# A change to a kernel

A Trainium2 kernel in raw Bass. Each change is traced through the code before it is run; then its result is given, and at the end why.

## The inputs

From the reference program:

~~~python
kernel_name = 'mk_vit_tower_postln_d1_tok_img768_r4_0dd60a'
~~~

The reference program's inputs, by name, type and shape:

~~~text
x: float32 [64, 224, 224, 3]
L0_tok_W: float32 [768, 192]
L0_tok_b: float32 [192]
L0_tok_class_token: float32 [192]
L0_tok_pos_emb: float32 [197, 192]
L0_attn_w_attn: float32 [192, 576]
L0_attn_b_attn: float32 [576]
L0_attn_w_proj: float32 [192, 192]
L0_attn_b_proj: float32 [192]
L0_ffn_Wg: float32 [192, 8]
L0_ffn_W1: float32 [8, 192, 1024]
L0_ffn_W2: float32 [8, 512, 192]
~~~

## The kernel

This version passes the check below. Parts that the changes do not touch are left out, as marked.

~~~python
from contextlib import ExitStack
import concourse.bass as bass
from concourse import mybir
F32 = mybir.dt.float32
F32R = mybir.dt.float32r
F16 = mybir.dt.float16
BF16 = mybir.dt.bfloat16
I32 = mybir.dt.int32
U32 = mybir.dt.uint32
ALU = mybir.AluOpType
ACT = mybir.ActivationFunctionType
AX = mybir.AxisListType
P = 128
B, T, C = 64, 197, 192
N = B * T
NH, HD = 12, 16
KT = 768 // P
C2 = C - P
CH = C // 2
NPAIR = B // 2
TI = T + 1
TP = 2 * TI
# ... lines 23 to 25 left out
E, K2 = 8, 2
CX = E + C
WA = 4 * C + E
# ... lines 29 to 41 left out
WCOLS = 2 * 2 * HID + HM * C
# ... lines 43 to 45 left out
VW1 = CH + NH // 2
KV = 2 * NH * VW1
ROWS_QK = 3 * 2 * HD
# ... lines 49 to 59 left out
def uses(bank, stages, before=None):
# ... lines 61 to 63 left out
def uses_before(i, bank):
    if isinstance(i, int):
        return sum(uses(bank, stages_of(n)) for n in range(i))
    return i * uses(bank, ALL) + (uses_before(FIRST, bank) - FIRST * uses(bank, ALL))
def loop(eng, first, end):
    return eng.bass.Fori(first, end, engines=[eng.engine], hint_back_edge=True)
# ... lines 70 to 77 left out
def wait(eng, sem, value):
    if not (isinstance(value, int) and value <= 0):
        eng.wait_ge(sem, value)
class Words:
    def __init__(self, eng, words):
        self.eng, self.words, self.n = eng, words, 0
    def wait(self, *waits):
        for sem, value in waits:
            wait(self.eng, sem, value)
        self.n += 1
        w = self.words
        self.eng.tensor_tensor(w[:, self.n:self.n + 1], w[:, 0:1], w[:, 0:1], ALU.add)
def is_step(n):
    return not isinstance(n, int) or 0 <= n < NSTEP
# ... lines 92 to 110 left out
        self.eng, self.sem, self.base, self.n = eng, sem, base, 0
# ... lines 112 to 118 left out
def repeat(ap, n):
    s = list(ap.shape)
    return ap.unsqueeze(1).broadcast_to([s[0], n] + s[1:])
def attention_block(nc, d):
    with ExitStack() as ctx:
        def sb(name, shape, dt):
            return ctx.enter_context(nc.sbuf_tensor(name, shape, dt))
        def sem(name):
            return ctx.enter_context(nc.semaphore(name))
        wtok_hi, wtok_lo = (sb(n, [P, KT, 2 * P], F32R) for n in ("wtok_hi", "wtok_lo"))
        wa_hi, wa_lo = sb("wa_hi", [P, 2, WA], F32R), sb("wa_lo", [P, 2, WA], F32R)
        wp, wpt = sb("wp", [CH + 1, 2, CX], F32), sb("wp_turned", [CH, 2, C], F32)
        wg, wgc = sb("wg", [CH, 2, E], F32), sb("wg_centred", [CH, 2, E], F32)
        share, bpc = sb("share", [CH, P], F32), sb("bp_columns", [CH, 2], F32)
        bps = sb("bp_wide", [CH, 2, P], F32)
        bqk, bv = sb("bqk", [P, 3], F32), sb("bv", [CH, 2], F32)
        bvs = sb("bv_columns", [CH, 2, P], F32)
        bp = sb("bp", [P, CX], F32)
        postab, biastab = sb("postab", [P, 2, TI], F32), sb("biastab", [P, 2, TI], F32)
        addend = sb("addend", [P, 2, TI], F32)
        ident = sb("ident", [P, P], F32)
        masks = sb("masks", [P, 4, P], BF16)
        identb, maskb, onesb, lowb = (masks[:, n, :] for n in range(4))
        iota8, kbase = sb("iota8", [P, E], F32), sb("kbase", [P, 4, K2], F32)
        valid, tid = sb("valid", [P, 4], F32), sb("tid", [P, 4], F32)
# ... lines 144 to 146 left out
        x = sb("x", [P, KT, TP], F32)
        x_hi, x_lo = (sb(n, [P, KT, TP], F32R) for n in ("x_hi", "x_lo"))
        ht = [sb(f"ht{n}", [P, TP], F32) for n in range(2)]
        h0_hi, h0_lo, h1 = ([sb(f"{n}_{m}", [P, TP], F32R) for m in range(2)]
                            for n in ("h0_hi", "h0_lo", "h1"))
        qk_hi = [sb(f"qk_hi{n}", [P, TP], F32R) for n in range(3)]
        qk_lo = [sb(f"qk_lo{n}", [P, TP], F32R) for n in range(3)]
        q = [sb(f"q{n}", [P, 2, 2, NH // 2, TI], F32R) for n in range(2)]
        k = [sb(f"k{n}", [P, 2, NH // 2, TI], F32R) for n in range(2)]
        vp = [sb(f"vp{n}", [P, KV], F32) for n in range(2)]
        wtok = vp[0][:, 0:KT * 2 * P].rearrange("p (a b) -> p a b", a=KT)
        raw = vp[1][:, 0:2 * WA]
        hres = [sb(f"hres{n}", [P, 4, CX], F32) for n in range(2)]
# ... lines 160 to 163 left out
        rd, rb = sb("rd", [P, 2, TI], F32), sb("rb", [CH, 2, TI], F32)
        y = [sb(f"y{n}", [CH + 1, 2, TI], F32) for n in range(2)]
        r = sb("r", [P, 4, CX], F32)
# ... lines 167 to 175 left out
        ohb, acc = sb("ohb", [P, 4, K2 * E], BF16), sb("acc", [P, 5, K2 * E], BF16)
        pos, po = sb("pos", [P, 4, K2 * E], F32), sb("po", [P, 4, K2 * E], F32)
        carry = sb("carry", [P, K2 * E], F32)
        shift = sb("shift", [P, 4], F32)
        dif, ex, den = (sb(n, [P, 4], F32) for n in ("dif", "ex", "den"))
        G = [ctx.enter_context(nc.psum_tensor(f"G{n}", [P, 512], F32)) for n in range(2)]
        Y = ctx.enter_context(nc.psum_tensor("Y", [P, 512], F32))
# ... lines 183 to 190 stand in the diff
        drained = [sem("general0_drained"), sem("general1_drained")]
        s_x, s_xhi, s_xlo = sem("x_loaded"), sem("x_hi_part"), sem("x_split")
        s_ef, s_ed = sem("embedded"), sem("embedding_drained")
        s_hhi, s_hlo, s_qkhi = sem("h_hi_part"), sem("h_split"), sem("qk_hi_part")
        s_qkw = [sem("qk_stored0"), sem("qk_stored1")]
        s_qkr = [[sem(f"qk_spread{im}_{n}") for n in range(2)] for im in range(2)]
        s_s, s_m = sem("scores_full"), sem("max_ready")
# ... lines 198 to 200 left out
        s_yc, s_rd, s_ym = sem("y_copied"), sem("reciprocal_ready"), sem("y_ready")
        s_rb = [sem("reciprocal_spread0"), sem("reciprocal_spread1")]
        s_d3 = sem("vector_step3")
        s_var, s_rstd = sem("variance_ready"), sem("rstd_ready")
        s_dif, s_ex = sem("gate_difference"), sem("gate_exp")
        s_shift = sem("mean_shift")
        s_x1, s_slot = sem("x1_ready"), sem("slots_ready")
# ... lines 208 to 216 stand in the diff
            return Banks(i, stages_of(i) if isinstance(i, int) else ALL, full, drained)
        def score_step(s):
            idx = (s - LAG) % STEPS
            return idx // 6, idx % 6, 2 if s < LAG else 1
        def value_step(s):
            idx = (s - LAG_PV) % STEPS
            return idx // 6, idx % 6, 3 if s < 0 else 2 if s < LAG_PV else 1
        def parity(par, back):
            return par if back % 2 == 0 else 1 - par
# ... lines 226 to 236 stand in the diff
            def store_qk(g, par, t):
                g.wait_drained(sp, f"QK{t}")
                for n, src in enumerate((qk_hi, qk_lo)):
                    dst = d["qk"][par, n, :, t * P:(t + 1) * P, :].rearrange("m p c -> p m c")
                    sp.dma_start(dst, src[t][:].bitcast(F32).rearrange("p (m c) -> p m c", m=2))\
                        .then_inc(s_qkw[par], 16)
            def spread_q(par, im):
                for b in range(2):
                    for c, hl in enumerate((0, 0, 1)):
                        row = 2 * HD * c + HD * b
                        src = d["qk"][par, hl, im, b * C // 2:(b + 1) * C // 2, :]
                        sp.dma_start(q[par][row:row + HD, im, b].bitcast(F32),
                                     src.rearrange("(p j) c -> p j c", p=HD)).then_inc(s_qkr[im][par], 16)
            def spread_k(par, im):
                for c, hl in enumerate((0, 1, 0)):
                    row = 2 * HD * c
                    src = d["qk"][par, hl, im, C:2 * C, :]
                    sp.dma_start(k[par][row:row + 2 * HD, im].bitcast(F32),
                                 src.rearrange("(p j) c -> p j c", p=2 * HD)).then_inc(s_qkr[im][par], 16)
            def body(i, turn, par, stages):
                g = body_at(i)
                for s in range(STEPS):
                    n = (i - 1) * STEPS + s
                    if 1 in stages and s in (2, 3, 5):
                        if s == 2:
                            wait(sp, s_s, (i - 1) * STEPS)
                            sp.wait_ge(s_qset, 5)
                        store_qk(g, par, (2, 3, 5).index(s))
                    if s == 8 and 4 in stages:
                        p, po_ = i - 3, 1 - par
                        sp.wait_ge(s_x1, p + 1)
                        for t, (im, hf, _, _) in enumerate(TILES):
                            at = bass.ds(p * (2 * T) + (im * T + hf * P), REAL[t])
                            src = pay[po_][0:REAL[t], t, :]
                            for dst, part in ((d["x1"][at, :], src), (d["xin"][at, 0:C], src),
                                              (d["xin"][at, C:XW], src[:, P:C])):
                                sp.dma_start(dst, part).then_inc(s_st1[po_], 16)
                    if s == 7 and 1 in stages:
                        wait(sp, s_st, (i - 2) * STEPS + 6)
                        sp.wait_ge(s_qset, 5)
                        sp.wait_ge(s_qkw[par], (turn + 1) * (QW * 16))
                        spread_q(par, 0)
                        spread_k(par, 0)
                    if s == 9 and 1 in stages:
                        wait(sp, s_st, (i - 1) * STEPS)
                        spread_q(par, 1)
                    if s == 10 and 1 in stages:
                        spread_k(par, 1)
            run_bodies(sp, body)
            for par in range(2):
                sp.wait_ge(s_st1[par], NPAIR // 2 * 12 * 16)
        @block.gpsimd
        def _(pool):
            for t, value in ((half, -0.5), (share, 1.0 / C), (blank, 0.0), (word_v, 0.0), (word_p, 0.0),
# ... lines 291 to 296 stand in the diff
            def x_rest(p, t):
                pool.wait_ge(s_xhi, p * KT + (t + 1))
                pool.tensor_tensor(x_lo[:, t], x[:, t], x_hi[:, t].bitcast(F32), ALU.subtract)\
                    .then_inc(s_xlo, 1)
            for t in range(KT):
                x_rest(0, t)
            def body(i, turn, par, stages):
                for s in range(STEPS):
                    m = (i - 1) * STEPS + (s - LAG)
                    if s == 4 and 4 in stages:
# ... lines 307 to 310 left out
                        pool.tensor_tensor(shift[:], mv[:, :, 0], rstd[:], ALU.mult).then_inc(s_shift, 1)
# ... lines 312 to 323 left out
                    if s % 3 != 2 and 5 in stages:
# ... lines 325 to 328 left out
                        pool.indirect_dma_start(
                            d["lists"][:, :],
                            bass.IndirectOffsetOnAxis(ap=slot[o][0:REAL[t], t, c:c + 1], axis=0),
                            entry[o][0:REAL[t], t, c, :], None,
                            bounds_check=NSLOT - 1, oob_is_err=False).then_inc(s_sc[o], 16)
                    if s < KT and "E" in stages:
                        x_rest(i + 1, s)
            run_bodies(pool, body)
            for par in range(2):
# ... lines 338 to 355 stand in the diff
                    m = (i - 1) * STEPS + (s - LAG)
                    if s % 3 == 2 and is_step((i - 1) * STEPS + (s - 1) - LAG_PV):
                        im, j, back = value_step(s - 1)
                        grp = j // 3
                        u = (i - back) * 4 + (im * 2 + grp)
                        wait(act, s_ym, u - 1)
                        act.wait_ge(s_pv, (i - 1) * STEPS + (s - LAG_PV))
                        act.activation(ysb[0:VW1, grp, :], Y[0:VW1, 0:TI], ACT.Copy).then_inc(s_yc, 1)
                    if is_step(m):
# ... lines 365 to 367 left out
                        act.activation(p32[b][:, :, 0:TI], ST[0][:, 0:TP].rearrange("p (h c) -> p h c", h=2),
# ... lines 369 to 372 left out
                    if s % 3 == 0 and is_step((i - 1) * STEPS + (s - 2) - LAG_PV):
# ... lines 374 to 377 left out
                        src = rd[CH:VW1, grp, :].unsqueeze(1).broadcast_to([NH // 2, HD, TI])
                        act.dma_start(rb[:, grp, :], src).then_inc(s_rb[grp], 16)
                    if s == 0 and 1 in stages:
                        if not isinstance(i, int) or i >= 2:
                            body_at(i - 1).wait_drained(act, "V3")
                        for t in range(2):
                            act.wait_ge(s_ed, i * 2 + (t + 1))
                            act.activation((h0_hi, h1)[t][par][:], ht[t][:], ACT.Copy).then_inc(s_hhi, 1)
                    for name in g.pieces(s):
                        src = G[g.bank[name]]
                        if name[:2] == "QK":
# ... lines 389 to 392 left out
                            act.activation(qk_hi[t][:], src[:, 0:TP], ACT.Identity,
                                           bias=bqk[:, t:t + 1]).then_inc(s_qkhi, 1)
                        elif name[:2] == "MX":
# ... lines 396 to 398 left out
                            act.activation(nm[im][0:NH, :], src[0:NH, 0:TI], ACT.Copy)\
                                .then_inc(drained[g.bank[name]], 1)
                            g.wait_drained(act, name)
                            dst = q[par if im else 1 - par][ROWS_QK:ROWS_QK + 1, im]
                            act.dma_start(dst.rearrange("o b j c -> o (b j) c").bitcast(F32),
                                          nm[im][0:NH, :].bitcast(F32)).then_inc(s_nmd[im], 16)
                        elif name[0] == "V":
                            t = int(name[1])
                            im, hf, _, rows = TILES[t]
                            g.wait_full(act, name)
                            if t < 2:
# ... lines 410 to 415 stand in the diff
                                           ACT.Copy).then_inc(s_vc, 1)
                            if 4 in stages:
                                g.wait_drained(act, "PR1")
                            act.activation(hres[1 - par][0:rows, t, :], src[0:rows, C:C + CX], ACT.Copy)\
                                .then_inc(drained[g.bank[name]], 1)
                        elif name == "RT":
                            act.wait_ge(s_dif, i - 2)
                            act.activation(ex[:], dif[:], ACT.Exp).then_inc(s_ex, 1)
                    if s in (6, 7) and 4 in stages:
                        o = 1 - par
                        if s == 6:
                            act.wait_ge(s_shift, i - 2)
                            if not isinstance(i, int) or i >= 5:
# ... lines 429 to 431 left out
                        for t in (0, 1) if s == 6 else (2, 3):
                            ins = act.activation(pay[o][:, t, :], r[:, t, E:], ACT.Identity,
                                                 bias=shift[:, t:t + 1], scale=rstd[:, t:t + 1])
                        if s == 7:
                            ins.then_inc(s_x1, 1)
                    if s < KT and "E" in stages:
                        if s == 0:
                            act.wait_ge(s_ef, (i + 1) * 2)
                            act.wait_ge(s_x, (i + 2) * 16)
                        x_round(i + 1, s)
                    if s == 8 and "E" in stages and (not isinstance(i, int) or i + 2 < NPAIR):
                        act.wait_ge(s_xlo, (i + 2) * KT)
                        act.dma_start(x[:], d["xt"][i + 2]).then_inc(s_x, 16)
            run_bodies(act, body)
# ... lines 446 to 469 stand in the diff
                return mm
            def embed(p, ft, k0):
                if ft == 0:
                    pe.wait_ge(s_xlo, p * KT + (k0 + 2))
                if k0 == 0:
                    wait(pe, s_ed, p * 2 + ft)
                w = slice(ft * P, (ft + 1) * P)
                for t in (k0, k0 + 1):
                    for c, (wt, xp) in enumerate(((wtok_hi, x_hi), (wtok_lo, x_hi), (wtok_hi, x_lo))):
                        mm = pe.matmul(EB[:, 0:TP], wt[:, t, w], xp[:, t],
# ... lines 480 to 488 stand in the diff
                          start=True, stop=True)
                return pe.matmul(ST[1][0:T1, 0:2 * T1], kt[rows, im, j, P:TI], qt[rows, im, :, j, P:TI],
                                 start=True, stop=True)
            def scores(im, j, qt, kt):
                rows = slice(0, ROWS_QK)
                for b in range(2):
# ... lines 495 to 498 left out
                pe.matmul(S[0][:, 0:2 * P], identb, repeat(maskb, 2), start=False, stop=True)
                own = S[1][0:T1, 0:TP].rearrange("p (h c) -> p h c", h=2)[:, :, P:TI]
                return pe.matmul(own, identb[0:T1, 0:T1], repeat(maskb[0:T1, 0:T1], 2), start=False, stop=True)
            def values(im, j, b):
                for hh in range(2):
                    h = 2 * j + hh
                    v0 = vp[im][:, h * VW1:(h + 1) * VW1]
                    v1 = vp[im][0:T1, (NH + h) * VW1:(NH + h + 1) * VW1]
                    pe.matmul(Y[0:VW1, 0:TI], v0, p32[b][:, hh, 0:TI],
                              start=(h % 6 == 0), stop=False)
                    mm = pe.matmul(Y[0:VW1, P:TI], v1, p32[b][0:T1, hh, TI:TI + T1],
                                   start=False, stop=(h % 6 == 5))
                return mm
            def body(i, turn, par, stages):
                g = body_at(i)
                for s in range(STEPS):
# ... lines 515 to 522 left out
                    if 2 in stages:
                        if s % 6 == 0:
                            pe.wait_ge(s_qset, 5)
                            pe.wait_ge(s_qkr[s // 6][1 - par], (turn + par) * (QR * 16))
                        wait(pe, s_m, n)
                        scores(s // 6, s % 6, q[1 - par], k[1 - par]).then_inc(s_s, 1)
                    if is_step(n - LAG_PV):
                        im, j, back = value_step(s)
                        m = n - LAG_PV
# ... lines 532 to 538 stand in the diff
                    for name in g.pieces(s):
                        b = g.bank[name]
                        if name[:2] == "MX":
                            im = int(name[2])
                            pe.wait_ge(s_m, (i - 1) * STEPS + (0 if im else 6))
                            g.wait_free(pe, name)
                            pe.transpose(G[b][:, 0:P], rm[im][:, 0, :], ident[:])
                            pe.transpose(G[b][:, P:TI], rm[im][0:T1, 1, :], ident[0:T1, 0:T1])\
                                .then_inc(full[b], 1)
                        elif name[:2] == "QK":
                            t = int(name[2])
                            if t == 0:
                                pe.wait_ge(s_hlo, (i + 1) * 2)
                            g.wait_free(pe, name)
                            w = slice(t * P, (t + 1) * P)
                            five(G[b][:, 0:TP],
                                 [wa_hi[:, 0, w], wa_hi[:, 0, w], wa_lo[:, 0, w], wa_hi[:, 1, w],
# ... lines 556 to 558 left out
                        elif name[0] == "V":
# ... lines 560 to 564 left out
                            out, outv = G[b][0:rows, 0:C + CX], G[b][0:rows, 0:CX]
                            pe.matmul(out, h0_hi[hp][:, c], wa_hi[:, 0, w], start=True, stop=False)
                            pe.matmul(outv, h0_hi[hp][:, c], wa_lo[:, 0, v], start=False, stop=False)
                            pe.matmul(out, h0_lo[hp][:, c], wa_hi[:, 0, w], start=False, stop=False)
                            pe.matmul(outv, h1[hp][:, c], wa_lo[:, 1, v], start=False, stop=False)
                            pe.matmul(out, h1[hp][:, c], wa_hi[:, 1, w], start=False, stop=True)\
                                .then_inc(full[b], 1)
                        elif name[:2] == "PR":
# ... lines 573 to 575 left out
                            for hf in range(2):
                                rows, col = T1 if hf else P, hf * P
                                for f in range(2):
                                    feat = slice(0, CH + 1 - f)
                                    mm = pe.matmul(G[b][0:rows, hf * CX:(hf + 1) * CX],
                                                   y[im][feat, f, col:col + rows], wp[feat, f, :],
                                                   start=(f == 0), stop=(f == 1))
                            mm.then_inc(full[b], 1)
                        elif name == "RT":
# ... lines 585 to 587 left out
                            pe.matmul(G[b][:, 0:w], onesb, acc[:, 0:4].rearrange("p a b -> p (a b)"),
                                      start=True, stop=False)
                            pe.matmul(G[b][:, 0:w], lowb, ohb[:].rearrange("p a b -> p (a b)"),
                                      start=False, stop=True)
                            pe.matmul(G[b][:, w:w + K2 * E], onesb, acc[:, 4], start=True, stop=True)\
                                .then_inc(full[b], 1)
                    if "E" in stages and s in EMBED:
                        embed(i + 1, *EMBED[s])
# ... lines 596 to 612 stand in the diff
            dve.tensor_tensor(wgc[:], wg[:], repeat(G[0][0:CH, 0:E], 2), ALU.subtract).then_inc(s_wg, 1)
            dve.wait_ge(s_wpg, 1)
# ... lines 615 to 645 stand in the diff
                p = i - 3
                ch = Chain(dve, s_d3, p * D3)
                pb = entry[1 - par]
                for s in range(STEPS):
                    n = (i - 1) * STEPS + s
                    if 2 in stages:
                        im, j = s // 6, s % 6
# ... lines 653 to 661 left out
                        dve.tensor_reduce(rm[im][0:T1, 1, j:j + 7:6],
                                          S[1][0:T1, 0:TP].rearrange("p (h c) -> p h c", h=2),
                                          AX.X, ALU.max, negate=True).then_inc(s_m, 1)
                    if s % 3 == 2 and is_step(n - LAG_PV - 4):
# ... lines 666 to 668 left out
                        dve.tensor_tensor(y[im][0:CH, grp, :], ysb[0:CH, grp, :], rb[:, grp, :],
                                          ALU.mult).then_inc(s_ym, 1)
                    if s % 3 == 2 and is_step(n - LAG_PV - 1):
# ... lines 672 to 676 left out
                        dve.reciprocal(rd[CH:VW1, grp, :], ysb[CH:VW1, grp, :])\
                            .then_inc(s_rd, 1)
                    if s == 0 and 1 in stages:
                        dve.wait_ge(s_hhi, i * 2 + 1)
                        dve.tensor_tensor(h0_lo[par][:], ht[0][:], h0_hi[par][:].bitcast(F32), ALU.subtract)\
                            .then_inc(s_hlo, 1)
                        dve.wait_ge(s_hhi, i * 2 + 2)
                        dve.tensor_tensor(h1[par][C2:P], ht[1][C2:P], h1[par][C2:P].bitcast(F32), ALU.subtract)\
                            .then_inc(s_hlo, 1)
                    for name in g.pieces(s):
                        b = g.bank[name]
                        src = G[b]
                        if name[:2] == "QK":
                            t = int(name[2])
                            dve.wait_ge(s_qkhi, i * 3 + (t + 1))
                            dve.scalar_tensor_tensor(
                                out=qk_lo[t][:], in0=src[:, 0:TP], scalar=bqk[:, t:t + 1],
                                in1=qk_hi[t][:].bitcast(F32), op0=ALU.add, op1=ALU.subtract)\
                                .then_inc(drained[b], 1)
                        elif name[:2] == "PR":
# ... lines 697 to 701 left out
                            for hf in range(2):
                                t = 2 * im + hf
                                rows = TILES[t][3]
                                ins = dve.tensor_tensor(r[0:rows, t, :],
                                                        src[0:rows, hf * CX:(hf + 1) * CX],
                                                        hr[0:rows, t, :], ALU.add)
                            ins.then_inc(drained[b], 1)
                            if name == "PR1":
# ... lines 710 to 719 left out
                                ch.mark(dve.tensor_scalar(mv[:, :, 0], mv[:, :, 0], -1.0, None, ALU.mult))
                                dve.tensor_scalar(rstd[:], mv[:, :, 1], EPS, None, ALU.add)\
                                    .then_inc(s_var, 1)
                        elif name == "RT":
                            g.wait_full(dve, name)
                            w = 4 * K2 * E
                            ch.mark(dve.tensor_tensor(
                                pos[:], src[:, 0:w].rearrange("p (a b) -> p a b", a=4),
                                repeat(carry[:], 4), ALU.add))
                            ch.sync()
                            dve.tensor_tensor(carry[:], src[:, w:w + K2 * E], carry[:], ALU.add)\
                                .then_inc(drained[b], 1)
                            ch.mark(dve.tensor_tensor(po[:], pos[:], ohb[:], ALU.mult))
                            ch.sync()
                            ch.mark(dve.tensor_reduce(
                                rank[:], po[:].rearrange("p a (b c) -> p a b c", b=K2), AX.X, ALU.add))
                            ch.mark(dve.scalar_tensor_tensor(
                                out=sl[:], in0=idf[:], scalar=float(K2 * SEG), in1=kbase[:],
                                op0=ALU.mult, op1=ALU.add))
# ... lines 739 to 747 left out
                    if s == 7 and 4 in stages:
# ... lines 749 to 751 left out
                        ch.mark(dve.tensor_tensor(
                            oh[:], iota8[:].unsqueeze(1).unsqueeze(1).broadcast_to([P, 4, K2, E]),
                            idf[:].unsqueeze(3).broadcast_to([P, 4, K2, E]), ALU.is_equal))
                        ch.sync()
                        ch.mark(dve.tensor_tensor(
                            ohb[:], oh[:].rearrange("p a b c -> p a (b c)"),
                            valid[:].unsqueeze(2).broadcast_to([P, 4, K2 * E]), ALU.mult))
                        ch.sync()
                        for t in range(4):
                            ch.mark(dve.tensor_tensor(acc[:, t + 1], acc[:, t], ohb[:, t], ALU.add))
                            ch.sync()
                        ch.mark(dve.tensor_tensor(dif[:], top[:, :, 1], top[:, :, 0], ALU.subtract))
                        ch.sync()
                        dve.wait_ge(s_rstd, p + 1)
                        dve.tensor_tensor(dif[:], dif[:], rstd[:], ALU.mult).then_inc(s_dif, 1)
                    if s == 10 and 4 in stages:
                        o = 1 - par
                        if not isinstance(i, int) or p >= 2:
# ... lines 770 to 773 left out
                        ch.mark(dve.tensor_scalar(over[:], rank[:], float(CAP), FAR,
                                                  ALU.is_ge, ALU.mult))
                        ch.mark(dve.tensor_tensor(sl[:], sl[:], rank[:], ALU.add))
                        ch.sync()
                        ch.mark(dve.tensor_tensor(slot[o][:], sl[:], over[:], ALU.add))
                        dve.wait_ge(s_ex, p + 1)
                        ch.mark(dve.tensor_scalar(den[:], ex[:], 1.0, None, ALU.add))
                        ch.sync()
                        ch.mark(dve.reciprocal(pb[:, :, 0, 0], den[:]))
                        for c in range(K2):
                            ch.mark(dve.tensor_copy(pb[:, :, c, 1].bitcast(I32), tid[:]))
                        ch.sync()
                        ch.mark(dve.tensor_scalar(tid[:], tid[:], float(2 * T), None, ALU.add))
# ... lines 787 to 792 stand in the diff
                    embedded(i + 1, 1)
            run_bodies(dve, body)
def expert_block(nc, d):
    CPE = K2 * SEG // TILE3
    NCH = E * CPE
    NB = 8
    W1C = 2 * 2 * HID
    with ExitStack() as ctx:
        def sb(name, shape, dt):
            return ctx.enter_context(nc.sbuf_tensor(name, shape, dt))
        def sem(name):
            return ctx.enter_context(nc.semaphore(name))
        ident = sb("e_ident", [P, P], F32)
        raw = [sb(f"e_raw{n}", [P, WCOLS], F32) for n in range(2)]
# ... lines 807 to 820 left out
        XT = [ctx.enter_context(nc.psum_tensor(f"XT{n}", [P, 512], F32)) for n in range(2)]
        UP = [ctx.enter_context(nc.psum_tensor(f"UP{n}", [P, 512], F32)) for n in range(2)]
        GT = [ctx.enter_context(nc.psum_tensor(f"GT{n}", [P, 512], F32)) for n in range(2)]
        Y = [ctx.enter_context(nc.psum_tensor(f"Y{n}", [P, 512], F32)) for n in range(2)]
        s_id = sem("e_ident_loaded")
        s_raw = [sem("weights0_loaded"), sem("weights1_loaded")]
        s_whi, s_wlo = sem("e_weights_hi"), sem("e_weights_split")
# ... lines 828 to 837 left out
        def row_of(cc, t):
            return bass.IndirectOffsetOnAxis(ap=entry[cc % NB][:, t, 1:2].bitcast(I32), axis=0)
# ... lines 840 to 845 left out
        def parts(j, e):
            cols, to = weight_piece(j)
            src = raw[e][:, cols]
# ... lines 849 to 853 left out
        def _(sp):
            chunk_entries = d["lists"].rearrange("(n p t) c -> n p t c", p=P, t=3)
            def load_entries(cc):
                if cc >= NB:
                    for t in range(3):
                        n = 3 * (cc - NB) + t
                        sp.wait_ge(s_out[n % 6], 16 * (n // 6 + 1))
                sp.dma_start(entry[cc % NB][:], chunk_entries[cc]).then_inc(s_entry[cc % NB], 16)
            for cc in range(4):
                load_entries(cc)
            sp.dma_start(ident[:], d["ident"]).then_inc(s_id, 16)
            for e in range(2):
                sp.dma_start(raw[e][:], d["wexp"][e]).then_inc(s_raw[e], 16)
            for cc in range(NCH):
                wait(sp, s_split, cc - 1)
# ... lines 869 to 871 left out
                if cc % CPE == 2 and x + 2 < E:
                    sp.wait_ge(s_wlo, 10 * (x + 1))
                    sp.dma_start(raw[x % 2][:], d["wexp"][x + 2]).then_inc(s_raw[x % 2], 16)
        @block.gpsimd
        def _(pool):
# ... lines 877 to 888 left out
            for j in range(10):
                src, hi, _ = parts(j, 0)
                pool.tensor_copy(hi, src).then_inc(s_whi, 1)
            def scatter(cc, t):
# ... lines 893 to 898 left out
                pool.indirect_dma_start(
                    d["x1"][:, :], row_of(cc, t), yout[q][:], None, bounds_check=N - 1, oob_is_err=False, compute_op=ALU.add)\
# ... lines 901 to 903 left out
            for cc in range(NCH):
# ... lines 905 to 910 left out
                if x < E:
# ... lines 912 to 915 left out
                    pool.tensor_copy(hi, src).then_inc(s_whi, 1)
# ... lines 917 to 925 left out
        def _(pe):
            pe.wait_ge(s_id, 16)
            def turn_rows(cc):
                pe.wait_ge(s_rows[cc % 2], 48 * (cc // 2 + 1))
                for b in range(2):
                    for t in range(3):
                        mm = pe.transpose(XT[b][:, t * P:(t + 1) * P], rows[cc % 2][:, t, b * P:(b + 1) * P],
                                          ident[:])
                mm.then_inc(s_xt, 1)
            def first(cc, m):
# ... lines 936 to 941 left out
                for bank, c in ((GT[m % 2], HID + m * P), (UP[m % 2], m * P)):
                    w = slice(c, c + P)
                    for k, (a, b) in enumerate(((w1_hi[e][:, 0, w], x0_hi[q]), (w1_hi[e][:, 0, w], x0_lo[q]),
                                                (w1_lo[e][:, 0, w], x0_hi[q]), (w1_hi[e][:, 1, w], x1[q]),
                                                (w1_lo[e][:, 1, w], x1[q]))):
                        mm = pe.matmul(bank[:, 0:TILE3], a, b[:], start=(k == 0), stop=(k == 4))
                mm.then_inc(s_ug, 1)
            def second(cc, t):
# ... lines 950 to 955 left out
                for m in range(HM):
# ... lines 957 to 963 left out
                    if m == HM - 1:
                        mm = wide()
                mm.then_inc(s_y, 1)
# ... lines 967 to 977 left out
        def _(act):
            def rows_hi(cc):
                act.wait_ge(s_xt, cc + 1)
                act.activation(x0_hi[cc % 2][:], XT[0][:, 0:TILE3], ACT.Copy).then_inc(s_xhi, 1)
                act.activation(x1[cc % 2][:], XT[1][:, 0:TILE3], ACT.Copy).then_inc(s_xhi, 1)
            def y_lo(cc, t):
                n = 3 * cc + t
                act.wait_ge(s_y, n + 1)
                act.activation(ylo[n % 2][:], Y[n % 2][:, C:2 * C], ACT.Copy,
                               scale=weight_of(cc, t)).then_inc(s_ylo, 1)
            def hidden_hi(cc, m):
                act.wait_ge(s_a, 4 * cc + m + 1)
                act.activation(a_hi[cc % 2][:, m], a32[m % 2][:], ACT.Copy).then_inc(s_ahi, 1)
# ... lines 991 to 1005 left out
        def _(dve):
            def split_piece(k, j, e):
                dve.wait_ge(s_whi, k)
                src, hi, lo = parts(j, e)
                dve.tensor_tensor(lo, src, hi.bitcast(F32), ALU.subtract).then_inc(s_wlo, 1)
            for j in range(10):
                split_piece(j + 1, j, 0)
            def rows_lo(cc):
                q = cc % 2
                dve.wait_ge(s_xhi, 2 * cc + 2)
                dve.tensor_tensor(x0_lo[q][:], XT[0][:, 0:TILE3], x0_hi[q][:].bitcast(F32), ALU.subtract)
                dve.tensor_tensor(x1[q][C2:P, :], XT[1][C2:P, 0:TILE3], x1[q][C2:P, :].bitcast(F32),
                                  ALU.subtract).then_inc(s_split, 1)
            def y_out(cc, t):
# ... lines 1020 to 1022 left out
                dve.scalar_tensor_tensor(out=yout[q][:], in0=Y[n % 2][:, 0:C], scalar=weight_of(cc, t),
                                         in1=ylo[n % 2][:], op0=ALU.mult, op1=ALU.add).then_inc(s_yout, 1)
            def hidden_lo(cc, m):
                dve.wait_ge(s_ahi, 4 * cc + m + 1)
                dve.tensor_tensor(a_lo[cc % 2][:, m], a32[m % 2][:], a_hi[cc % 2][:, m].bitcast(F32),
                                  ALU.subtract).then_inc(s_alo, 1)
            rows_lo(0)
            for cc in range(NCH):
                x = cc // CPE + 1
                for m in range(HM):
                    wait(dve, s_alo, 4 * cc + m - 1)
                    dve.wait_ge(s_gate, 4 * cc + m + 1)
                    dve.tensor_tensor(a32[m % 2][:], UP[m % 2][:, 0:TILE3], gate[m % 2][:], ALU.mult)\
# ... lines 1036 to 1047 left out
def last_block(nc, d, out):
# ... lines 1049 to 1055 left out
    with ExitStack() as ctx:
        def sb(name, shape, dt):
            return ctx.enter_context(nc.sbuf_tensor(name, shape, dt))
        def sem(name):
            return ctx.enter_context(nc.semaphore(name))
# ... lines 1061 to 1086 left out
        def _(sp):
            def body(c, turn, q, rows, t):
                wait(sp, s_o, c - (NB - 1))
                src = x_v[c] if rows == P else rest(d["x1"], 0)
                sp.dma_start(a[q][0:rows, 0:t, :], src).then_inc(s_in[q], 16)
            chunks(sp, body)
        @block.gpsimd
        def _(pool):
# ... lines 1095 to 1102 left out
            def body(c, turn, q, rows, t):
                if not isinstance(c, int) or c:
# ... lines 1105 to 1108 left out
        def _(dve):
            words = Words(dve, word_v)
            dve.wait_ge(s_half, 2)
            def turned_mean(c, q, rows, t):
                dve.wait_ge(s_rstd, c + 1)
                dve.scalar_tensor_tensor(out=shift[q][0:rows, 0:t], in0=mv[q][0:rows, 0:t, 0], scalar=-1.0,
                                         in1=rstd[q][0:rows, 0:t], op0=ALU.mult, op1=ALU.mult)\
                    .then_inc(s_shift, 1)
            def body(c, turn, q, rows, t):
# ... lines 1118 to 1121 left out
                if not isinstance(c, int) or c:
# ... lines 1123 to 1128 left out
                dve.tensor_scalar(var[q][0:rows, 0:t], mv[q][0:rows, 0:t, 1], EPS, None, ALU.add)\
# ... lines 1130 to 1133 left out
        def _(act):
            def body(c, turn, q, rows, t):
                wait(act, s_st[q], turn * 16)
                act.wait_ge(s_shift, c + 1)
                for n in range(t):
                    ins = act.activation(o[q][0:rows, n, :], a[q][0:rows, n, :], ACT.Identity,
                                         bias=shift[q][0:rows, n:n + 1], scale=rstd[q][0:rows, n:n + 1])
                ins.then_inc(s_o, 1)
                act.wait_ge(s_o, c + 1)
                dst = out_v[c] if rows == P else rest(out, 0)
                act.dma_start(dst, o[q][0:rows, 0:t, :]).then_inc(s_st[q], 16)
# ... lines 1145 to 1147 left out
def build(nc, d, out):
    d = dict(d)
    d["qk"] = nc.dram_tensor("qk_features", [2, 2, 2, 2 * C, TI], F32).ap()
# ... lines 1151 to 1156 left out
def kernel(x, L0_tok_W, L0_tok_b, L0_tok_class_token, L0_tok_pos_emb, L0_attn_w_attn,
# ... lines 1158 to 1165 left out
    px = px.reshape(KT, P, NPAIR, 2, T - 1)
    xt = np.zeros((NPAIR, P, KT, 2, TI), f32)
    xt[..., 1:T] = px.transpose(2, 1, 0, 3, 4)
    ins["xt"] = xt.reshape(NPAIR, P, KT, TP)
    twice = np.concatenate([np.arange(C), np.arange(P, C)])
    ins["wtok"] = np.asarray(L0_tok_W)[:, twice].reshape(KT, P, 2 * P).transpose(1, 0, 2)
    def feature_tiles(w):
        return np.stack([w[:P], np.concatenate([w[P:], w[P:]])], axis=1)
    def halves(w):
        return w.reshape(2, CH, -1).transpose(1, 0, 2)
# ... lines 1176 to 1179 left out
    ins["raw"] = feature_tiles(wa).reshape(P, -1)
    ins["wp"] = halves(np.asarray(L0_attn_w_proj))
    ins["wpt"] = halves(np.asarray(L0_attn_w_proj).T)
    ins["bqk"] = ba[:2 * C].reshape(3, P).T
    ins["bv"] = ba[2 * C:].reshape(2, CH).T
    bp = np.asarray(L0_attn_b_proj)
    ins["bpc"] = bp.reshape(2, CH).T
    ins["bp"] = np.broadcast_to(np.concatenate([np.zeros(E, f32), bp]), (P, CX))
# ... lines 1188 to 1191 left out
    ins["pos"] = image_columns(np.asarray(L0_tok_pos_emb))
    ins["bias"] = image_columns(np.concatenate([np.asarray(L0_tok_class_token)[None],
                                                np.broadcast_to(np.asarray(L0_tok_b), (T - 1, C))]))
    wg = np.asarray(L0_ffn_Wg)
    ins["wg"] = halves(wg)
# ... lines 1197 to 1202 left out
    ins["ident"] = np.eye(P, dtype=f32)
    ins["masks"] = np.stack([np.eye(P), np.where(n[None] > n[:, None], -1e30, 0.0), np.ones((P, P)),
                             n[:, None] < n[None]], axis=1).astype(bf16)
    ins["iota8"] = np.broadcast_to(np.arange(E, dtype=f32), (P, E))
    ins["kbase"] = np.broadcast_to(np.arange(K2, dtype=f32) * SEG, (P, 4, K2))
    ins["valid"] = np.stack([n < r for r in REAL], axis=1).astype(f32)
    ins["tid"] = np.stack([im * T + hf * P + n for im, hf, _, _ in TILES], axis=1).astype(f32)
# ... lines 1210 to 1219 left out
~~~

## The check

Each version is built for the chip and then run in the instruction-level simulator with its race detector on. The run must end, and the outputs must be finite and agree with the reference within bounds. A version can fail by a data race, a semaphore race, a deadlock, NaN or inf, wrong values, a read of memory that it has not written, or a refusal by the build. The simulator fills memory that was never written with NaN and refuses most reads of bytes that still belong to an earlier tile.

## Change 1, to the kernel above

~~~diff
--- before.py
+++ after.py
@@ -183,8 +183,9 @@
         EB = ctx.enter_context(nc.psum_tensor("EB", [P, 512], F32))
         S = [ctx.enter_context(nc.psum_tensor(f"S{n}", [P, 512], F32)) for n in range(2)]
         ST = [ctx.enter_context(nc.psum_tensor(f"ST{n}", [P, 512], F32)) for n in range(2)]
-        s_w, s_const = sem("weights_loaded"), sem("constants_ready")
+        s_tok, s_w, s_const = sem("token_weights_loaded"), sem("weights_loaded"), sem("constants_ready")
         s_whi, s_wsplit, s_set = sem("weights_hi"), sem("weights_split"), sem("buffers_set")
+        s_toksplit = sem("token_weights_split")
         s_blank, s_clear = sem("blank_ready"), sem("lists_cleared")
         s_bias, s_qset, s_vset = sem("bias_product"), sem("q_and_k_set"), sem("v_set")
         full = [sem("general0_full"), sem("general1_full")]
@@ -208,9 +209,10 @@
         s_st1 = [sem("x1_stored0"), sem("x1_stored1")]
         s_sc = [sem("rows_scattered0"), sem("rows_scattered1")]
         s_avg, s_wg, s_wpg = sem("gate_average"), sem("gate_centred"), sem("gate_folded")
-        loads = [(wpt, "wpt"), (wg, "wg"), (bpc, "bpc"), (bqk, "bqk"), (bv, "bv"), (bp, "bp"), (postab, "pos"),
-                 (biastab, "bias"), (ident, "ident"), (masks, "masks"), (iota8, "iota8"),
-                 (kbase, "kbase"), (valid, "valid"), (tid, "tid")]
+        loads = [(wpt, "wpt"), (wg, "wg"), (bpc, "bpc"), (bv, "bv"), (bp, "bp"), (postab, "pos"), (biastab, "bias")]
+        late_loads = [(bqk, "bqk"), (ident, "ident"), (masks, "masks"), (iota8, "iota8"), (kbase, "kbase"),
+                      (valid, "valid"), (tid, "tid")]
+        LOADS = 16 * (len(loads) + len(late_loads) + 2)
         SETS = 12
         QW, QR = 6, 9
         def body_at(i):
@@ -226,11 +228,10 @@
         block = ctx.enter_context(nc.Block())
         @block.sync
         def _(sp):
-            sp.dma_start(wtok, d["wtok"]).then_inc(s_w, 16)
+            sp.dma_start(wtok, d["wtok"]).then_inc(s_tok, 16)
+            sp.dma_start(x[:], d["xt"][0]).then_inc(s_x, 16)
             sp.dma_start(raw, d["raw"]).then_inc(s_w, 16)
-            sp.dma_start(x[:], d["xt"][0]).then_inc(s_x, 16)
-            sp.dma_start(wp[0:CH, :, E:], d["wp"]).then_inc(s_w, 16)
-            for dst, name in loads:
+            for dst, name in late_loads:
                 sp.dma_start(dst[:], d[name]).then_inc(s_w, 16)
             sp.wait_ge(s_xlo, KT)
             sp.dma_start(x[:], d["xt"][1]).then_inc(s_x, 16)
@@ -291,6 +292,7 @@
                              (r, 0.0), (acc, 0.0), (carry, 0.0), (entry[0], 0.0),
                              (entry[1], 0.0), (rm[0], 0.0), (rm[1], 0.0)):
                 pool.memset(t[:], value).then_inc(s_set, 1)
+            pool.memset(q[1][:].bitcast(F32), 0.0).then_inc(s_qset, 1)
             pool.wait_ge(s_set, SETS)
             words = Words(pool, word_p)
             pool.memset(blank[:, :, 1:2].bitcast(I32), FAR_ROW).then_inc(s_blank, 1)
@@ -338,18 +340,22 @@
                 pool.wait_ge(s_sc[par], NPAIR // 2 * 8 * 16)
         @block.scalar
         def _(act):
+            act.dma_start(wp[0:CH, :, E:], d["wp"]).then_inc(s_w, 16)
+            for dst, name in loads:
+                act.dma_start(dst[:], d[name]).then_inc(s_w, 16)
             act.wait_ge(s_blank, 1)
             act.dma_start(d["lists"].rearrange("(p a) c -> p (a c)", p=P),
                           blank[:].rearrange("p a c -> p (a c)")).then_inc(s_clear, 16)
-            act.wait_ge(s_w, 16 * (len(loads) + 3))
+            act.wait_ge(s_tok, 16)
             act.activation(wtok_hi[:], wtok, ACT.Copy).then_inc(s_whi, 1)
-            act.wait_ge(s_wg, 2)
-            act.activation(wa_hi[:].rearrange("p a b -> p (a b)"), raw, ACT.Copy).then_inc(s_whi, 1)
             def x_round(p, t):
                 act.activation(x_hi[:, t], x[:, t], ACT.Copy).then_inc(s_xhi, 1)
             act.wait_ge(s_x, 16)
             for t in range(KT):
                 x_round(0, t)
+            act.wait_ge(s_w, LOADS)
+            act.wait_ge(s_wg, 2)
+            act.activation(wa_hi[:].rearrange("p a b -> p (a b)"), raw, ACT.Copy).then_inc(s_whi, 1)
             def body(i, turn, par, stages):
                 g = body_at(i)
                 for s in range(STEPS):
@@ -410,6 +416,8 @@
                                 wait(act, s_pv, (i - 2) * STEPS + 6)
                             else:
                                 wait(act, s_pv, (i - 2) * STEPS + 12)
+                            if isinstance(i, int) and i == 1:
+                                act.wait_ge(s_vset, 4)
                             dst = bass.AP(vp[im], hf * NH * VW1,
                                           [[KV, rows], [6 * VW1, 2], [VW1 + HD, 6], [1, HD]])
                             act.activation(dst, src[0:rows, 0:C].rearrange("p (g h e) -> p g h e", g=2, h=6),
@@ -446,24 +454,6 @@
             act.wait_ge(s_clear, 16)
         @block.tensor
         def _(pe):
-            pe.wait_ge(s_w, 16 * (len(loads) + 3))
-            pe.wait_ge(s_set, SETS)
-            for f in range(2):
-                mm = pe.matmul(G[0][:, 0:E], share[:], wg[:, f, :], start=(f == 0), stop=(f == 1))
-            mm.then_inc(s_avg, 1)
-            pe.wait_ge(s_wg, 2)
-            for h in range(2):
-                for f in range(2):
-                    mm = pe.matmul(G[1][0:CH, h * E:(h + 1) * E], wpt[:, f, h * CH:(h + 1) * CH], wgc[:, f, :],
-                                   start=(f == 0), stop=(f == 1))
-            mm.then_inc(s_wpg, 1)
-            pe.wait_ge(s_const, 4)
-            for f in range(2):
-                pe.matmul(G[1][:, 0:CX], bvs[:, f, :], wp[0:CH, f, :], start=(f == 0), stop=False)
-            for f in range(2):
-                mm = pe.matmul(G[1][:, 0:E], bps[:, f, :], wgc[:, f, :], start=False, stop=(f == 1))
-            mm.then_inc(s_bias, 1)
-            pe.wait_ge(s_wsplit, 1)
             def five(out, lhs, rhs):
                 for n in range(5):
                     mm = pe.matmul(out, lhs[n], rhs[n], start=(n == 0), stop=(n == 4))
@@ -480,9 +470,30 @@
                                        start=(t == 0 and c == 0), stop=(t == KT - 1 and c == 2))
                 if k0 == KT - 2:
                     mm.then_inc(s_ef, 1)
-            for ft in range(2):
-                for k0 in range(0, KT, 2):
-                    embed(0, ft, k0)
+            pe.wait_ge(s_toksplit, 1)
+            for k0 in range(0, KT, 2):
+                embed(0, 0, k0)
+            pe.wait_ge(s_w, LOADS)
+            pe.wait_ge(s_set, SETS)
+            for f in range(2):
+                mm = pe.matmul(G[0][:, 0:E], share[:], wg[:, f, :], start=(f == 0), stop=(f == 1))
+            mm.then_inc(s_avg, 1)
+            embed(0, 1, 0)
+            pe.wait_ge(s_wg, 2)
+            for h in range(2):
+                for f in range(2):
+                    mm = pe.matmul(G[1][0:CH, h * E:(h + 1) * E], wpt[:, f, h * CH:(h + 1) * CH], wgc[:, f, :],
+                                   start=(f == 0), stop=(f == 1))
+            mm.then_inc(s_wpg, 1)
+            embed(0, 1, 2)
+            pe.wait_ge(s_const, 4)
+            for f in range(2):
+                pe.matmul(G[1][:, 0:CX], bvs[:, f, :], wp[0:CH, f, :], start=(f == 0), stop=False)
+            for f in range(2):
+                mm = pe.matmul(G[1][:, 0:E], bps[:, f, :], wgc[:, f, :], start=False, stop=(f == 1))
+            mm.then_inc(s_bias, 1)
+            embed(0, 1, 4)
+            pe.wait_ge(s_wsplit, 1)
             def turned_scores(im, j, qt, kt):
                 rows = slice(0, ROWS_QK + 1)
                 pe.matmul(ST[0][:, 0:TP], kt[rows, im, j, 0:P], qt[rows, im, :, j, :],
@@ -532,7 +543,7 @@
                         if j % 3 == 0:
                             wait(pe, s_yc, (i - back) * 4 + (im * 2 + j // 3))
                         if j == 0:
-                            pe.wait_ge(s_vset, 2)
+                            pe.wait_ge(s_vset, 4)
                             pe.wait_ge(s_vc, (i - back) * 4 + (2 * im + 2))
                         pe.wait_ge(s_mask, m * 2 + 2)
                         values(im, j, (s + 1) % 3).then_inc(s_pv, 1)
@@ -596,17 +607,28 @@
             run_bodies(pe, body)
         @block.vector
         def _(dve):
+            def embedded(p, t):
+                dve.wait_ge(s_ef, p * 2 + (t + 1))
+                wait(dve, s_hlo, p * 2)
+                dve.scalar_tensor_tensor(
+                    out=ht[t][:].rearrange("p (a b) -> p a b", a=2),
+                    in0=EB[:, 0:TP].rearrange("p (a b) -> p a b", a=2),
+                    scalar=1.0 / 255.0, in1=repeat(addend[:, t], 2),
+                    op0=ALU.mult, op1=ALU.add).then_inc(s_ed, 1)
+            dve.memset(q[0][:].bitcast(F32), 0.0).then_inc(s_qset, 1)
             for n in range(2):
-                dve.memset(q[n][:].bitcast(F32), 0.0).then_inc(s_qset, 1)
+                dve.memset(y[n][CH:CH + 1, 0, :], 1.0).then_inc(s_qset, 1)
+            dve.wait_ge(s_whi, 1)
+            dve.tensor_tensor(wtok_lo[:], wtok, wtok_hi[:].bitcast(F32), ALU.subtract).then_inc(s_toksplit, 1)
             for n in range(2):
                 ins = dve.memset(k[n][ROWS_QK:ROWS_QK + 1].bitcast(F32), 1.0)
             ins.then_inc(s_qset, 1)
-            for n in range(2):
-                dve.memset(y[n][CH:CH + 1, 0, :], 1.0).then_inc(s_qset, 1)
-            dve.wait_ge(s_w, 16 * (len(loads) + 3))
+            dve.wait_ge(s_w, LOADS)
             dve.tensor_tensor(addend[:], postab[:], biastab[:], ALU.add).then_inc(s_const, 1)
             dve.tensor_copy(bvs[:], bv[:].unsqueeze(2).broadcast_to([CH, 2, P])).then_inc(s_const, 1)
             dve.tensor_copy(bps[:], bpc[:].unsqueeze(2).broadcast_to([CH, 2, P])).then_inc(s_const, 1)
+            dve.wait_ge(s_const, 1)
+            embedded(0, 0)
             dve.wait_ge(s_avg, 1)
             gates = raw.rearrange("p (a b) -> p a b", a=2)[:, :, 3 * C:3 * C + E]
             dve.tensor_tensor(gates, gates, repeat(G[0][:, 0:E], 2), ALU.subtract).then_inc(s_wg, 1)
@@ -615,31 +637,15 @@
             dve.tensor_copy(wp[0:CH, :, 0:E], G[1][0:CH, 0:2 * E].rearrange("p (a b) -> p a b", a=2))\
                 .then_inc(s_const, 1)
             dve.wait_ge(s_whi, 2)
-            dve.tensor_tensor(wtok_lo[:], wtok, wtok_hi[:].bitcast(F32), ALU.subtract)
             dve.tensor_tensor(wa_lo[:].rearrange("p a b -> p (a b)"), raw,
                               wa_hi[:].rearrange("p a b -> p (a b)").bitcast(F32), ALU.subtract)\
                 .then_inc(s_wsplit, 1)
             dve.wait_ge(s_bias, 1)
             dve.tensor_tensor(wp[CH:CH + 1, 0, :], G[1][CH:CH + 1, 0:CX], bp[CH:CH + 1], ALU.add).then_inc(s_const, 1)
-            dve.wait_ge(s_wsplit, 1)
-            for n in range(2):
-                dve.memset(vp[n][:], 0.0).then_inc(s_vset, 1)
-            dve.wait_ge(s_vset, 2)
-            for n in range(2):
-                dve.memset(bass.AP(vp[n], CH, [[KV, P], [6 * VW1, 4], [VW1 + 1, 6]]), 1.0).then_inc(s_vset, 1)
             dve.wait_ge(s_set, SETS)
             dve.wait_ge(s_const, 5)
             words = Words(dve, word_v)
             D3 = 25
-            def embedded(p, t):
-                dve.wait_ge(s_ef, p * 2 + (t + 1))
-                wait(dve, s_hlo, p * 2)
-                dve.scalar_tensor_tensor(
-                    out=ht[t][:].rearrange("p (a b) -> p a b", a=2),
-                    in0=EB[:, 0:TP].rearrange("p (a b) -> p a b", a=2),
-                    scalar=1.0 / 255.0, in1=repeat(addend[:, t], 2),
-                    op0=ALU.mult, op1=ALU.add).then_inc(s_ed, 1)
-            embedded(0, 0)
             embedded(0, 1)
             def body(i, turn, par, stages):
                 g = body_at(i)
@@ -787,6 +793,15 @@
                         dve.tensor_tensor(pb[:, :, 1, 0], ex[:], pb[:, :, 0, 0], ALU.mult)\
                             .then_inc(s_slot, 1)
                         assert ch.n == D3, ch.n
+                    if isinstance(i, int) and i == 0 and s == 6:
+                        dve.wait_ge(s_wsplit, 1)
+                        dve.wait_ge(s_toksplit, 1)
+                        for n in range(2):
+                            dve.memset(vp[n][:], 0.0).then_inc(s_vset, 1)
+                        dve.wait_ge(s_vset, 2)
+                        for n in range(2):
+                            dve.memset(bass.AP(vp[n], CH, [[KV, P], [6 * VW1, 4], [VW1 + 1, 6]]), 1.0)\
+                                .then_inc(s_vset, 1)
                     if s == 8 and "E" in stages:
                         embedded(i + 1, 0)
                 if "E" in stages:
~~~

### Trace

1. Hunks in order.
- New semaphores `s_tok`, `s_toksplit`.
- `loads` becomes two lists of seven; `LOADS` is defined.
- SP: wtok on `s_tok`, then x pair 0, raw, `late_loads`.
- Pool: memset of `q[1]` on `s_qset`.
- ACT: issues wp and `loads`; waits `s_tok`; wa_hi moves behind the x rounds; a `s_vset` wait in V at i == 1.
- PE: setup products interleaved with the embed(0, ...) pieces in EB; values wait on `s_vset` 4.
- DVE: `embedded` moves up, wtok_lo moves early, embedded(0, 0) comes before `s_avg`, and the vp memsets move into body 0, s == 6.

2. Load counts. `s_w` receives raw (1), wp (1), `loads` (wpt, wg, bpc, bv, bp, pos, bias = 7) and `late_loads` (bqk, ident, masks, iota8, kbase, valid, tid = 7). That is 16 DMAs, 256. `LOADS = 16 * (7 + 7 + 2)` = 256. Two queues feed one semaphore, and the Trainium skill (DMA: Bandwidth & Descriptors) warns that only a full count shows landed data. Every `s_w` wait asks for the whole 256, so no subset can meet it. wtok has its own semaphore with one DMA. x pair 1 goes out only after `sp.wait_ge(s_xlo, KT)`, so `s_x` 16 can mean only pair 0.

3. Is `s_qset` still 5? DVE q[0] 1, y two, k one; Pool q[1] one: 5. SP and PE wait for exactly 5, so the order between the two engines is immaterial. ACT's DMA of the row maximum into q follows an MX product, which follows scores, which follow the PE wait on 5. The new Pool memset has no PSUM operand and uses an F32 view.

4. wtok split. ACT: `act.wait_ge(s_tok, 16)`, wtok_hi, `s_whi` = 1. DVE: `dve.wait_ge(s_whi, 1)`, reads wtok and wtok_hi, then `s_toksplit`. DVE's read of the DMA data is ordered through ACT's wait. PE: `pe.wait_ge(s_toksplit, 1)`, so both halves are ready. `s_whi` 2 still comes only from wa_hi, later on the same ACT stream.

5. First embedding. PE embed(0, 0, k0) waits for `s_xlo` 2, 4, 6; Pool supplies them from `s_xhi` 1 to 6, which ACT supplies after `s_x` 16. Pool first waits only for its own `s_set` 12; the `s_blank` increment that ACT needs follows. At k0 = 4 `s_ef` becomes 1. None of this uses a constant from `s_w`.

6. The handshake by hand. PE then waits for `LOADS` and `s_set`, writes G[0], `s_avg` = 1, and embed(0, 1, 0) waits for `s_ed` 1. DVE after `LOADS` writes addend, bvs, bps (`s_const` = 3), waits `s_const` 1, runs embedded(0, 0) on `s_ef` 1, `s_ed` = 1. Both sides can move. DVE then takes `s_avg`, corrects raw and wgc, `s_wg` = 2. ACT has finished its x rounds and passes to wa_hi, `s_whi` = 2. PE writes G[1], `s_wpg` = 1, embed(0, 1, 2). DVE copies to wp, `s_const` = 4, waits `s_whi` 2, writes wa_lo, `s_wsplit` = 1, waits `s_bias`. PE passes `s_const` 4, produces the bias, `s_bias` = 1, embed(0, 1, 4), `s_ef` = 2. DVE writes the wp row, `s_const` = 5, then embedded(0, 1), `s_ed` = 2. No cycle.

7. Is addend visible in embedded(0, 0)? The Trainium skill's VectorE page says that program order does not make a same-engine read after a write safe. `dve.wait_ge(s_const, 1)` stands between, and only the addend add can bring the first increment, since bvs and bps follow it on DVE.

8. EB. embed(0, 1, 0) starts the bank anew at t == 0 only after `s_ed` 1, so DVE's read has ended. The pieces k0 = 2 and 4 accumulate into EB while the products between the pieces start groups in G[1]. The PSUM page limits the clearing of bits to one bank, and this is another bank. embed(1, 0, 0) waits for `s_ed` 2.

9. G[1] after the setup. DVE's last setup read of G[1] (`wp[CH:CH + 1, 0, :]`) comes after `s_wsplit`, and the PE only waits for `s_wsplit` 1. Formerly the `s_ed` 1 wait of the first embedding covered this read; embedded(0, 0) is now before it. What orders QK0? `pe.wait_ge(s_hlo, (i + 1) * 2)` = 2 at i = 0. DVE makes `s_hlo` in body 0, after `dve.wait_ge(s_const, 5)`. So QK0, and every later general product, follows that read. G[0] is covered by the PE's `s_wg` 2.

10. raw. DVE changes the gate columns after `LOADS`; ACT reads raw after `LOADS` and `s_wg` 2; DVE's wa_lo follows `s_whi` 2, which follows `s_wg`. wp is loaded at columns E: and written by DVE at 0:E, disjoint; PE reads after `LOADS` and `s_const` 4. ACT's later use of bqk is behind its own `LOADS` wait.

11. vp aliases wtok and raw. Bytes: wtok 1536 columns, raw 2 * 776 = 1552, KV 2 * 12 * 102 = 2448. The last readers are wtok_hi, wtok_lo, wa_hi, wa_lo. The moved memsets follow `s_whi` 2, `s_wsplit` 1 and `s_toksplit` 1, so all have ended. The zero fill reaches `s_vset` 2, DVE waits, and the ones bring 4.

12. Who touches vp first otherwise? ACT's V write waits for `s_pv` at `(i - 2) * STEPS + 6`. Values of pair p - 1, im 0, end at (p - 1) * 12 + 6, so V in body i serves pair i - 1 and the first is body 1. There the added wait requires `s_vset` 4 ahead of the write, for every t. DVE reaches s = 6 of body 0 without needing ACT's body 1, so no cycle. PE values wait for 4 too, so the ones are seen. The selection of bodies is left out, but tests such as `i >= 2` and `i >= 5` beside `isinstance(i, int)` show that bodies 0 and 1 are unrolled with integers.

13. x and h buffers. ACT's x_round(1, 0) waits for `s_ef` 2, after the last embed(0) read of x_hi. Pool's x_lo for pair 1 follows `s_xhi`, hence the same. ht[0] written early is read in body 0 after `s_ed` 1 by ACT and after `s_hhi` by DVE; embedded(1, 0) waits for `s_hlo` 2.

14. Weighing. Counts agree, the new order has no cycle, and no unordered access was found. The riskiest new access is the late vp fill against ACT's V store, closed by `act.wait_ge(s_vset, 4)` at i == 1; next is G[1], closed by the `s_hlo` wait of QK0. The remaining risk lies in the lines left out. The forecast is a pass.

Verdict before the run: it passes the check (chance of passing: 90 in 100).

### Result

The version passed the check. It also gave the right result on a Trainium2 chip.

## Why change 1 passed

A near version deadlocked:

~~~text
DeadlockException: Deadlock detected!
simulate(): machine quiescent with 57 timeline(s) still parked — deadlock:
  core 0 I-1739: parked on SemWait { wait: SyncWait { sync_type: semaphore, id: 120, ant_name: Some("embedding_drained"), wait_mode: sem_ge_imm, wait_value: Some(1), wait_reg: None }, receive_overhead_ns: 8 }
  core 0 I-3240: parked on SemWait { wait: SyncWait { sync_type: semaphore, id: 120, ant_name: Some("embedding_drained"), wait_mode: sem_ge_imm, wait_value: Some(1), wait_reg: None }, receive_overhead_ns: 29 }
~~~

From that version to this one:

~~~diff
--- before.py
+++ after.py
@@ -608,4 +608,12 @@
         @block.vector
         def _(dve):
+            def embedded(p, t):
+                dve.wait_ge(s_ef, p * 2 + (t + 1))
+                wait(dve, s_hlo, p * 2)
+                dve.scalar_tensor_tensor(
+                    out=ht[t][:].rearrange("p (a b) -> p a b", a=2),
+                    in0=EB[:, 0:TP].rearrange("p (a b) -> p a b", a=2),
+                    scalar=1.0 / 255.0, in1=repeat(addend[:, t], 2),
+                    op0=ALU.mult, op1=ALU.add).then_inc(s_ed, 1)
             dve.memset(q[0][:].bitcast(F32), 0.0).then_inc(s_qset, 1)
             for n in range(2):
@@ -620,4 +628,6 @@
             dve.tensor_copy(bvs[:], bv[:].unsqueeze(2).broadcast_to([CH, 2, P])).then_inc(s_const, 1)
             dve.tensor_copy(bps[:], bpc[:].unsqueeze(2).broadcast_to([CH, 2, P])).then_inc(s_const, 1)
+            dve.wait_ge(s_const, 1)
+            embedded(0, 0)
             dve.wait_ge(s_avg, 1)
             gates = raw.rearrange("p (a b) -> p a b", a=2)[:, :, 3 * C:3 * C + E]
@@ -637,13 +647,4 @@
             words = Words(dve, word_v)
             D3 = 25
-            def embedded(p, t):
-                dve.wait_ge(s_ef, p * 2 + (t + 1))
-                wait(dve, s_hlo, p * 2)
-                dve.scalar_tensor_tensor(
-                    out=ht[t][:].rearrange("p (a b) -> p a b", a=2),
-                    in0=EB[:, 0:TP].rearrange("p (a b) -> p a b", a=2),
-                    scalar=1.0 / 255.0, in1=repeat(addend[:, t], 2),
-                    op0=ALU.mult, op1=ALU.add).then_inc(s_ed, 1)
-            embedded(0, 0)
             embedded(0, 1)
             def body(i, turn, par, stages):
~~~

PE now places `embed(0, 1, 0)` between `s_avg` and `s_wpg`, and its first piece runs `wait(pe, s_ed, p * 2 + ft)`, here `s_ed` 1. The increment must therefore come before DVE needs anything PE produces after that point. `embedded(0, 0)`, called right after `dve.wait_ge(s_const, 1)`, gives it: it needs only `s_ef` 1, which PE's first three pieces produce, and `addend`.

In the near version `embedded(0, 0)` stood behind `dve.wait_ge(s_const, 5)`. DVE's fourth and fifth increments need `s_wpg` and `s_bias`. PE produces both after the parked `s_ed` wait, so PE and DVE waited on each other. The message shows two instructions parked on `embedding_drained` with `wait_value: Some(1)`. One is likely PE's wait in `embed(0, 1, 0)`; the other is likely ACT's `act.wait_ge(s_ed, i * 2 + (t + 1))` in body 0, reached because `s_wg` 2 had already come. DVE is likely among the other parked timelines.

The deciding rule is in the code: each engine runs its stream in order, so the producer of a wait may not sit behind something its waiter produces later. The early read of `addend` is ordered by `s_const` 1, whose first increment can only be the `addend` add.

The trace in hindsight. The forecast was right. Step 6 decided it: it places `s_ed` = 1 before DVE's wait on `s_avg` and runs the alternation to `s_ed` 2. Step 7 closes the cost of the early call, the read of `addend`. The recount gives 256 for `LOADS`, 5 for `s_qset`, and 1536, 1552 and 2448 columns for the aliased buffers. Step 12 rests partly on left-out lines for the unrolled bodies 0 and 1; the pass on this version supports that reading. The result also settles the doubt of step 9 about `G[1]` in the simulator, and the chip gave the right result separately.

To carry over. When setup products are interleaved with a pipelined product that waits for its bank to be drained, check that the draining instruction precedes, on its own engine, every wait fed by products issued after that bank wait. Then check that the drain's own operands are ready that early.
